# A change to a kernel

A Trainium2 kernel in raw Bass. Each change is traced through the code before it is run; then its result is given, and at the end why.

## The inputs

From the reference program:

~~~python
kernel_name = 'mk_prb_d1_jaxref_r8_dca872'
_drawn_inputs = setup_inputs
def setup_inputs(seed: int=0):
    np.random.seed(seed)
    _w = jnp.asarray
    def _L0_attn_setup():
        import jax, jax.numpy as jnp
        import numpy as np
        EMB = 128
        HEADS = 16
        HEAD_SIZE = EMB // HEADS
        B, T = (2, 256)
        key = jax.random.key(seed)
        k1, k2, k3 = jax.random.split(key, 3)
        x = jax.random.normal(k1, (B, T, EMB), dtype=jnp.float32)
        w_qkv = jax.random.normal(k2, (EMB, 3 * EMB), dtype=jnp.float32) * EMB ** (-0.5)
        w_proj = jax.random.normal(k3, (EMB, EMB), dtype=jnp.float32) * EMB ** (-0.5)
        b_proj = jnp.zeros((EMB,), dtype=jnp.float32)
        return {'x': x, 'w_qkv': w_qkv, 'w_proj': w_proj, 'b_proj': b_proj}
    _L0_attn_in = _L0_attn_setup()
    def _L0_ffn_setup():
        import jax, jax.numpy as jnp
        import numpy as np
        HIDDEN = 128
        INTER = 512
        N_EXPERTS = 8
        TOP_K = 2
        INIT_STD = 0.02
        key = jax.random.key(seed)
        ks = jax.random.split(key, 6)
        x = jax.random.normal(ks[0], (2, 128, HIDDEN), dtype=jnp.float32)
        Wg = jax.random.normal(ks[1], (N_EXPERTS, HIDDEN), dtype=jnp.float32) * INIT_STD
        W1 = jax.random.normal(ks[2], (N_EXPERTS, HIDDEN, INTER), dtype=jnp.float32) * INIT_STD
        b1 = jnp.zeros((N_EXPERTS, INTER), dtype=jnp.float32)
        W2 = jax.random.normal(ks[3], (N_EXPERTS, INTER, HIDDEN), dtype=jnp.float32) * INIT_STD
        b2 = jnp.zeros((N_EXPERTS, HIDDEN), dtype=jnp.float32)
        return {'x': x, 'Wg': Wg, 'W1': W1, 'b1': b1, 'W2': W2, 'b2': b2}
    _L0_ffn_in = _L0_ffn_setup()
    _d = {'L0_attn_x': _L0_attn_in['x'], 'L0_attn_w_qkv': _L0_attn_in['w_qkv'], 'L0_attn_w_proj': _L0_attn_in['w_proj'], 'L0_attn_b_proj': _L0_attn_in['b_proj'], 'L0_ffn_Wg': _L0_ffn_in['Wg'], 'L0_ffn_W1': _L0_ffn_in['W1'], 'L0_ffn_b1': _L0_ffn_in['b1'], 'L0_ffn_W2': _L0_ffn_in['W2'], 'L0_ffn_b2': _L0_ffn_in['b2']}
    _x0 = _d['L0_attn_x']
    _d['L0_attn_x'] = jax.random.normal(jax.random.fold_in(jax.random.key(seed), 1), (4, 1024, 128), dtype=_x0.dtype)
    del _x0
    return _d
def setup_inputs(seed=0):
    import zlib
    import numpy as np
    out = dict(_drawn_inputs(seed))
    spreads = {'L0_attn_b_proj': (0.0, 0.1), 'L0_ffn_b1': (0.0, 0.483), 'L0_ffn_b2': (0.0, 0.1)}
    factors = {}
    for name, (base, spread) in spreads.items():
        noise = np.random.default_rng([zlib.crc32(name.encode()), seed]).standard_normal(out[name].shape)
        drawn = base * np.exp(spread * noise) if base else spread * noise
        out[name] = jnp.asarray(drawn.astype(out[name].dtype))
    for name, factor in factors.items():
        out[name] = (out[name] * factor).astype(out[name].dtype)
    return out
~~~

## The kernel

This version passes the check below. Parts that the changes do not touch are left out, as marked.

~~~python
from contextlib import ExitStack
import concourse.bass as bass
import numpy as np
from concourse import mybir
F32 = mybir.dt.float32
F32R = mybir.dt.float32r
BF16 = mybir.dt.bfloat16
I32 = mybir.dt.int32
ACT = mybir.ActivationFunctionType
ALU = mybir.AluOpType
AX = mybir.AxisListType
B, T, C = 4, 1024, 128
TOK = B * T
P = 128
NT = TOK // P
TPB = T // P
H, D = 16, 8
HG = 4
G4 = H // HG
UNITS = B * G4
E, I = 8, 512
CH = I // P
W = 512
EPS = 1e-5
SCALE = float(D) ** -0.5
LOW = -3.0e38
MASKED = -1.0e30
BK = 256
TOPK = 2
NBLK = (TOPK * TOK - E) // BK + E
GB = 4
FILL = 384
SLOTS = NBLK * BK
XW = C + 1
SPARE = 6
BACK = TOPK * TOK + SPARE * P
THR = TOK // BK
VD = D + 1
VPAD = 32
K_ID, K_MASK, K_U, K_ONE = 0, P, P + W, 2 * P + W
K_RANK = 3 * P + W
K_THR = K_RANK + E
K_LOWER = K_THR + THR
K_BLK = K_LOWER + E * E
K_DEST = K_BLK + NBLK
CONSTS = K_DEST + TOPK * NT + SPARE
SUB = []
for c_, j_ in ((0, 0), (1, 0), (1, 4)):
    if c_ and not j_:
        SUB += [(1, [(j, W, W, 0)]) for j in range(4)]
    else:
        SUB += [(c_, [(j_, P * j_, W, 0)]), (c_, [(j_ + 1, P * j_ + P, 3 * P, 0), (j_ + 3, P * j_ + 3 * P, P, 3 * P)]),
                (c_, [(j_ + 2, P * j_ + 2 * P, 2 * P, 0)])]
NS = len(SUB)
COLS = [sum(x[2] for x in pieces) for c, pieces in SUB]
DIAG = [s for s, (c, pieces) in enumerate(SUB) if pieces[0][1] == P * pieces[0][0]]
SECOND = 3
MAXES = [[(0, 0, P, 0), (2, 0, 3 * P, 0)], [(3, 0, W, 0)], [(1, 0, 2 * P, 0), (5, W, 2 * P, 0)]] + \
        [[(i, 0, W, 1)] for i in range(4, TPB)] + [[(4, W, P, 0), (6, W, 3 * P, 0)], [(7, W, W, 0)]]
NM = HG * len(MAXES)
HALF_M = HG * 3
EARLY_M = 18
FFN_UNIT = list(range(3, UNITS - 1))
GROUP_OF = {u: f for f, u in enumerate(FFN_UNIT)}
NGRP = len(FFN_UNIT)
FIRST = [NBLK * f // NGRP for f in range(NGRP + 1)]
VG_TILES = [[TPB * b + t for t in x] for b in range(B) for x in ((0, 1, 2), (3, 4, 5), (6, 7))]
NORM_TILES = [range(0, 4), range(4, 8)] + [range(TPB * b, TPB * b + TPB) for b in range(1, B)]
PIECES = 13
CLEAR_FROM, CLEAR_UNTIL = (1, 0), (3, SECOND)
SCATTER_FROM, SCATTER_STEPS = 9, 20
VECTOR_NORMS = 3
BESIDE_M = 3
ROUTE = 12
def scatters_in(n, s):
    return CLEAR_FROM <= (n, s) < CLEAR_UNTIL
def blocks_of(f):
    return range(FIRST[f], FIRST[f + 1])
def uses(f, i):
    return sum(FIRST[g + 1] - FIRST[g] > i for g in range(f + 1))
def user_before(f, i):
    for g in range(f - 1, -1, -1):
        if FIRST[g + 1] - FIRST[g] > i:
            return g, FIRST[g] + i
    return None
def sent(lane, f):
    return len(range(lane, BK // P * FIRST[f], SPARE))
def half_of(f, i):
    return [b for b in blocks_of(f) if (b - FIRST[f]) // 2 == i]
def maxima():
    return [("max", n, m) for n in range(UNITS) for m in range(NM)]
def with_negations(group):
    return list(group) + [("negate", x[1], int(x[2] == NM - 1)) for x in group if x[2] in (HALF_M - 1, NM - 1)]
def setup_parts():
    parts = [("stats", 0), ("stats", 1), ("weights",), ("norm", 0), ("norm", 1), ("warm", -1, -3, 11)]
    parts += [("xt", 0), ("warm", -1, -2, 3), ("xt", 1)]
    parts += [("qk", 0, j, c) for c in range(2) for j in range(2)]
    parts += [("relay", 0)] + [("fetch", e) for e in range(E)] + [("relay", 1)]
    parts += [("vg", 0), ("stats", 2), ("vg", 1), ("vg", 2), ("stats", 3), ("norm", 2), ("norm", 3)]
    parts.append(("warm", -1, 0, 6))
    early = maxima()[:EARLY_M]
    for i, x in enumerate(early):
        parts.extend(AHEAD.get(i, []))
        parts.extend(with_negations([x]))
        if i + 1 == HALF_M + 1:
            parts.append(("rows", 0, 0))
    parts.extend(AHEAD[EARLY_M])
    return parts
AHEAD = {0: [("xt", 2)], 2: [("xt", 3)], 4: [("stats", 4), ("norm", 4), ("vg", 3)], 6: [("vg", 4)], 7: [("vg", 5)],
         8: [("xt", 4)], 10: [("xt", 5)], 12: [("vg", 6)], 13: [("vg", 7)], 14: [("vg", 8)], 16: [("xt", 6)],
         EARLY_M: [("xt", 7), ("vg", 9), ("vg", 10), ("vg", 11)]}
BESIDE = {
    (0, 0): [("relay", 2), ("w1", 0), ("clear", 0), ("clear", 1)],
    (0, 1): [("route", 0), ("route", 1), ("w1", 1), ("clear", 2), ("clear", 3)],
    (0, 2): [("route", 2), ("route", 3), ("w1", 2), ("w1_out", 0), ("clear", 4), ("clear", 5)],
    (0, 3): [("route", 4), ("gate",), ("prefix",), ("w1", 3), ("w1_out", 1), ("clear", 6), ("clear", 7)],
    (0, 4): [("route", 5), ("route", 6), ("w1_out", 2), ("clear", 8), ("clear", 9)],
    (0, 5): [("route", 7), ("route", 8), ("w1_out", 3), ("clear", 10), ("clear", 11)],
    (0, 6): [("route", 9), ("route", 10), ("w1", 4), ("clear", 12)],
    (0, 7): [("route", 11), ("w1", 5), ("w1_out", 4)],
    (0, 8): [("w1", 6), ("w1_out", 5)],
    (0, 9): [("w1", 7), ("w1_out", 6)],
    (1, 0): [("w1_out", 7), ("bias_out",)],
}
def row_phase(n, s, maxima):
    low, high = [x for x in maxima if x[2] % HG < 2], [x for x in maxima if x[2] % HG >= 2]
    first = [(low, 1), (high, 0)] if len(low) >= len(high) else [(high, 0), (low, 1)]
    parts = []
    for beside, half in first:
        parts += beside[:1] + [("scores", n, s, half)] + beside[1:]
    return parts
def counts(n):
    if n in GROUP_OF and GROUP_OF[n] > 0:
        rest = NM - BESIDE_M * len(blocks_of(GROUP_OF[n]))
        return [rest * (i + 1) // NS - rest * i // NS for i in range(NS)]
    first = [9, 9] if n == 0 else [5, 4]
    rest = 0 if n == UNITS - 1 else 27 - (BESIDE_M * len(blocks_of(0)) if n == FFN_UNIT[0] else 0)
    return first + [rest * (i + 1) // 8 - rest * i // 8 for i in range(8)]
def unit_parts(n, stream):
    parts, f, nf = [], GROUP_OF.get(n), GROUP_OF.get(n + 1)
    late_rows = []
    def take(count):
        group = with_negations([next(stream) for _ in range(count)])
        late_rows.extend(("rows",) + x[1:] for x in group if x[0] == "negate")
        return group
    def late_values():
        if n > 0:
            parts.extend([("values", n - 1, NS - 1), ("evacuate", n - 1, 1)])
    if n >= 1 and n + 2 < UNITS:
        parts.append(("relay", n + 2))
    if f:
        for b in blocks_of(f):
            parts.append(("hidden", f, b))
            if b - FIRST[f] == 1:
                late_values()
            parts.extend(take(BESIDE_M))
        if f + 1 < NGRP:
            parts.append(("load_up", f + 1))
    subs = [(b, u) for b in blocks_of(f) for u in range(BK // P)] if f is not None else []
    step_of = [6, 6, 7, 7, 8, 8] if f == 0 else list(range(2, 8)) if len(subs) == 6 else list(range(1, 9))
    for s in range(NS):
        due, late_rows[:] = list(late_rows), []
        group = take(counts(n)[s])
        parts.append(("step", n, s))
        only = [x for x in group if x[0] == "max"]
        parts.extend(row_phase(n, s, only[:4]))
        parts.extend(x for x in group if x not in only[:4])
        if s == 0 and not f:
            late_values()
        if nf and s in (8, 9):
            parts.append(("rows_in", nf, s - 8))
        if s > 0:
            parts.append(("values", n, s - 1))
        parts.extend(due)
        parts.extend(BESIDE.get((n, s), []))
        if s == 1 and n > 0:
            parts.append(("turn", n - 1, 1))
        parts.extend(("send", f) + x for x, at in zip(subs, step_of) if at == s - 1)
        parts.extend(("down", f) + x for x, at in zip(subs, step_of) if at == s)
        if s == SECOND:
            parts.append(("evacuate", n, 0))
        if s == 3 and n % G4 == 0 and n > 0:
            parts.append(("columns", n // G4 - 1, 1))
        if s == 5:
            parts.append(("turn", n, 0))
        if s in (4, 6) and (n == 6 or (n % G4 == 0 and n > G4)):
            parts.append(("project", 0 if n == 6 else n // G4 - 1, s // 2 - 2))
        if s in (2, 3, 4, 5) and n % G4 == 1 and n // G4 + 1 < B:
            parts.append(("qk", n // G4 + 1, s % 2, s // 2 - 1))
        if s == 7 and n % G4 == G4 - 1:
            parts.append(("columns", n // G4, 0))
        if s == NS - 1 and n == UNITS - 1:
            parts.append(("project", B - 1, 0))
        if (n, s) in ((2, 3), (2, 7)):
            parts.append(("load_up", 0) if s == 3 else ("load_down", 0))
        if f == 0 and s == 2:
            parts.append(("load_rows", 0))
        if f == 0 and s in (3, 5, 7, 8):
            parts.append(("reload", (3, 5, 7, 8).index(s)))
        if f == 0 and s in (4, 5):
            parts.append(("rows_in", 0, s - 4))
        if f == 0 and s == 5:
            for b in blocks_of(0):
                parts.append(("hidden", 0, b))
                parts.extend(take(BESIDE_M))
            parts.append(("load_up", 1))
        if s == (9 if f == 0 else 8) and f is not None and f + 1 < NGRP:
            parts.append(("load_down", f + 1))
        if nf and s == 6:
            parts.append(("load_rows", nf))
        step = NS * n + s - SCATTER_FROM
        if 0 <= step < SCATTER_STEPS:
            parts.extend([("scatter", 0, 0)] * (TOPK * NT * (step + 1) // SCATTER_STEPS - TOPK * NT * step // SCATTER_STEPS))
        if n == UNITS - 1 and s in (0, 2):
            parts.extend(("fetch_back", b) for b in range(B) if (b > 0) == (s > 0))
        if n == UNITS - 1 and s in (2, 4, 6, 8):
            b = (2, 4, 6, 8).index(s)
            parts.append(("combine", b))
            if b < B - 1:
                parts.append(("store", b, 0))
    parts.extend(late_rows)
    return parts
def aim(n, s):
    if (n, s) == (0, 0):
        return 0
    return 2900 if n in GROUP_OF else 3300 if n == UNITS - 1 else 4000
def array_use(part):
    what = part[0]
    if what == "scores":
        return COLS[part[2]] // 2
    if what == "values":
        return 4 * COLS[part[2]]
    if what == "max":
        return W // 4
    return {"turn": 1024, "xt": 1024, "columns": 1024, "rows_in": 1024, "project": 2048, "down": 2048, "rows": 256,
            "qk": 3 * W, "vg": 9 * (C + E), "hidden": 12 * BK}.get(what, 0)
def fill(parts):
    out = []
    for i, x in enumerate(parts):
        if x[0] != "step":
            out.append(x)
            continue
        end = next((j for j in range(i + 1, len(parts)) if parts[j][0] == "step" or parts[j][0] == "hidden"), len(parts))
        n, s = x[1:]
        short = aim(n, s) - sum(array_use(y) for y in parts[i:end])
        if short > 0:
            out.append(("warm", n, s, -(-short // FILL)))
    return out
def schedule():
    parts, stream = setup_parts(), iter(maxima()[EARLY_M:])
    for n in range(UNITS):
        parts += unit_parts(n, stream)
    n = UNITS - 1
    parts += [("store", B - 1, 0), ("values", n, NS - 1), ("warm", n, NS, 4), ("evacuate", n, 1), ("turn", n, 1),
              ("warm", n, NS + 1, 4), ("columns", B - 1, 1), ("warm", n, NS + 2, 3), ("project", B - 1, 1),
              ("store", B - 1, 1)]
    parts = fill(parts)
    scatters = iter([(t, k) for k in range(TOPK) for t in range(NT)])
    return [("scatter",) + next(scatters) if x[0] == "scatter" else x for x in parts]
SCHED = schedule()
FREES = {"xt": "D", "qk": "D", "vg": "A", "max": "D", "prefix": "D", "rows": "A", "turn": "D", "columns": "A",
         "project": "D", "rows_in": "D", "down": "D"}
AUX = [x for x in SCHED if x[0] in FREES]
AUXI = {x: i for i, x in enumerate(AUX)}
NEXT_AUX = {x: next((y for y in SCHED[i:] if y[0] in FREES), None) for i, x in enumerate(SCHED) if x[0] == "warm"}
D_AFTER = {x: sum(FREES[y[0]] == "D" for y in AUX[:i + 1]) for i, x in enumerate(AUX)}
A_AFTER = {x: sum(FREES[y[0]] == "A" for y in AUX[:i + 1]) for i, x in enumerate(AUX)}
PAIRS = [x for x in SCHED if x[0] in ("scores", "hidden")]
PAIRI = {x: i for i, x in enumerate(PAIRS)}
HIGH = {x: i for i, x in enumerate(x for x in SCHED if x[0] in ("xt", "qk", "rows_in"))}
NORMS = {x: i for i, x in enumerate(x for x in SCHED if x[0] == "norm")}
STATS = {x: i for i, x in enumerate(x for x in SCHED if x[0] == "stats")}
XT = {x: i for i, x in enumerate(x for x in SCHED if x[0] == "xt")}
VALS = {x: i for i, x in enumerate(x for x in SCHED if x[0] == "values")}
EVAC = {x: i for i, x in enumerate(x for x in SCHED if x[0] == "evacuate")}
SELS = {x: i for i, x in enumerate(x for x in SCHED if x[0] == "scores" and x[2] in DIAG and not scatters_in(*x[1:3]))}
CLEARS = {x: i for i, x in enumerate(x for x in SCHED if x[0] == "scores" and x[2] in DIAG and scatters_in(*x[1:3]))}
TURNS = {x: i for i, x in enumerate(x for x in SCHED if x[0] == "turn")}
PROJ = {x: i for i, x in enumerate(x for x in SCHED if x[0] == "project")}
ROWS = {x: i for i, x in enumerate(x for x in SCHED if x[0] == "rows")}
RELAYS = [x for x in SCHED if x[0] == "relay"]
LAST_MAX = {(n, c): max(D_AFTER["max", n, m] for m in (range(HALF_M) if c == 0 else range(HALF_M, NM)))
            for n in range(UNITS) for c in range(2)}
PACED = {x: [y for y in SCHED[:i] if y[0] == "scores"][-1] for i, x in enumerate(SCHED)
         if x[0] == "scatter" and any(y[0] == "scores" for y in SCHED[:i])}
def both(table, n, s):
    return max(table["scores", n, s, half] for half in range(2)) + 1
def norm_of(r):
    return next(i for i, tiles in enumerate(NORM_TILES) if 4 * r in tiles)
def relays(n):
    return 16 * (6 + 7 * (n // 3))
def wait(eng, sem, value):
    if value > 0:
        eng.wait_ge(sem, value)
def bcast(ap, n):
    return ap.unsqueeze(len(ap.shape)).to_broadcast([*ap.shape, n])
def mid(ap, n):
    return ap.unsqueeze(1).to_broadcast([ap.shape[0], n, ap.shape[1]])
def layer_kernel(nc, x, w_qkv, w_proj, b_proj, Wg, W1, b1, W2, b2, consts, out):
    ctx = ExitStack()
    with ctx:
        def sb(name, shape, dt=F32):
            return ctx.enter_context(nc.sbuf_tensor(name, shape, dt))
        def sem(name):
            return ctx.enter_context(nc.semaphore(name))
# ... lines 306 to 310 left out
        blk_no = cst[0:1, K_BLK:K_BLK + NBLK]
        dest = [cst[:, K_DEST + NT * k:K_DEST + NT * k + NT] for k in range(TOPK)]
        spare = cst[:, K_DEST + TOPK * NT:K_DEST + TOPK * NT + SPARE]
        wall = sb("wall", [P, 3 * C + E])
        wh, wl = sb("wh", [P, 3 * C + E], F32R), sb("wl", [P, 3 * C + E], F32R)
        wp = sb("wp", [P, C])
        smallT, b2sum = sb("smallT", [P, 72]), sb("b2sum", [P, C])
        b1T, wgT = smallT[:, 0:32], smallT[:, 64:72]
        xrow = sb("xrow", [P, NT, XW])
        xn = xrow[:, :, 0:C]
        xh, xl = sb("xh", [P, TOK], F32R), sb("xl", [P, TOK], F32R)
# ... lines 322 to 325 left out
        zero = cmask[:, 0:C]
        v = sb("v", [P, NT * H * VD + VPAD])
        probs = sb("probs", [P, 2, HG, W])
        maxes, mrow = sb("maxes", [P, TPB, 2, HG]), sb("mrow", [P, 4, HG])
# ... lines 330 to 341 left out
        eb = sb("eb", [1, NBLK], I32)
        r12, posi = (wall[:, TOPK * NT * i:TOPK * NT * (i + 1)].rearrange("p (k t) -> p k t", k=TOPK) for i in range(2))
        posi = posi.bitcast(I32)
        w1_in = hid[:, :, :, :].rearrange("p a b c -> p (a b c)").rearrange("p (e i) -> p e i", i=I)
# ... lines 346 to 352 left out
        def gtile(i):
            return tmp[:, i * NT * E:(i + 1) * NT * E].rearrange("p (t e) -> p t e", e=E)
        norms = tmp[:, 6 * NT * E:]
        stats, meanvar = (norms[:, a * NT:(a + k) * NT].rearrange("p (t s) -> p t s", s=k) for a, k in ((0, 6), (6, 2)))
        rstd, veps = norms[:, 8 * NT:9 * NT], norms[:, 9 * NT:10 * NT]
        logits, eq, first1, rest, first2, slotv = (gtile(i) for i in range(6))
        scan = [attnT[:, 416 * i:416 * i + 416].rearrange("p (t e) -> p t e", e=E) for i in range(2)]
# ... lines 360 to 367 left out
        sc = [ctx.enter_context(nc.psum_tensor(f"sc{i}", [P, 2, W], F32)) for i in range(2)]
        aux = [ctx.enter_context(nc.psum_tensor(f"aux{i}", [P, W], F32)) for i in range(3)]
        ov = ctx.enter_context(nc.psum_tensor("ov", [P, W], F32))
        w1_scr = nc.dram_tensor("w1_scr", [E, P, 2 * I], F32, kind="Internal").ap()
        b1_scr = nc.dram_tensor("b1_scr", [P, E, CH], F32, kind="Internal").ap()
        b2_scr = nc.dram_tensor("b2_scr", [E, C], F32, kind="Internal").ap()
        xs = nc.dram_tensor("xs", [SLOTS, XW], F32, kind="Internal").ap()
        ys = nc.dram_tensor("ys", [BACK, C], F32, kind="Internal").ap()
        x_v = x.rearrange("b (t p) c -> p b t c", p=P)
        out_v = out.rearrange("b (t p) c -> p b t c", p=P)
        x_loaded = [sem(f"x_loaded{i}") for i in range(len(NORM_TILES))]
        c_loaded, s_loaded, w_loaded = sem("c_loaded"), sem("s_loaded"), sem("w_loaded")
        w1_loaded, p_loaded, b_stored, xs_zero = sem("w1_loaded"), sem("p_loaded"), sem("b_stored"), sem("xs_zero")
        b_loaded, b_summed = sem("b_loaded"), sem("b_summed")
        chain, small_zero, smallT_ready, smallT_done = sem("chain"), sem("small_zero"), sem("smallT_ready"), sem("smallT_done")
        pchain, mv_ready, rstd_ready = sem("pchain"), sem("mv_ready"), sem("rstd_ready")
        xn_ready = [sem(f"xn_ready{i}") for i in range(len(NORM_TILES))]
        wall_ready, wh_done, wl_done = sem("wall_ready"), sem("wh_done"), sem("wl_done")
        w1h_done, w1l_done, w1_stored = sem("w1h_done"), sem("w1l_done"), sem("w1_stored")
        zeroed, zrow_zero, v_ones = sem("zeroed"), sem("zrow_zero"), sem("v_ones")
        cnt_ready, dlt_ready, ex_ready, slots_ready = sem("cnt_ready"), sem("dlt_ready"), sem("ex_ready"), sem("slots_ready")
        scattered, reloaded, gathered = sem("scattered"), [sem(f"reloaded{b}") for b in range(B)], [sem(f"gathered{b}") for b in range(B)]
        relayed = [sem(f"relayed{i}") for i in range(3)]
        aux_ready, aux_d, aux_a, high_done = sem("aux_ready"), sem("aux_d"), sem("aux_a"), sem("high_done")
# ... lines 392 to 400 left out
        def bank(part):
            return aux[AUXI[part] % 3]
        def pair(part):
            return sc[PAIRI[part] % 2]
        @block.sync
        def _(sp):
            for i, tiles in enumerate(NORM_TILES):
                t0, m = tiles[0], len(tiles)
                sp.dma_start(xn[:, t0:t0 + m, :], x_v[:, t0 // TPB, t0 % TPB:t0 % TPB + m]).then_inc(x_loaded[i], 16)
                if i == 1:
# ... lines 411 to 417 left out
            for part in SCHED:
                what = part[0]
                if what == "relay":
                    n = part[1]
                    i, rows = n % 3, slice(32 * (n % G4), 32 * (n % G4) + 32)
                    if n < 3:
                        sp.wait_ge(zeroed, 7)
                    else:
                        sp.wait_ge(sc_ready, both(PAIRI, n - 3, NS - 1))
                    if n % G4 == 0:
# ... lines 428 to 460 left out
                elif what == "reload":
                    b = part[1]
                    if b == 0:
                        sp.wait_ge(scattered, 16 * TOPK * NT)
                    sp.dma_start(res[:, TPB * b:TPB * b + TPB, :], x_v[:, b]).then_inc(reloaded[b], 16)
                elif what == "load_rows":
                    f = part[1]
                    if f == 0:
                        sp.wait_ge(scattered, 16 * TOPK * NT)
                    else:
                        sp.wait_ge(aux_ready, AUXI["rows_in", f - 1, 1] + 1)
                        sp.wait_ge(back_ready, f)
                    sp.dma_start(xsin[:, 0:2 * len(blocks_of(f)), :],
                                 xs[BK * FIRST[f]:BK * FIRST[f + 1]].rearrange("(t p) c -> p t c", p=P)) \
                        .then_inc(rows_loaded, 16)
# ... lines 476 to 505 left out
                    sp.wait_ge(aux_ready, AUXI["qk", B - 1, 1, 1] + 1)
                    rows = ys[TOPK * T * b:TOPK * T * (b + 1)].rearrange("(t p k) c -> k p t c", p=P, k=TOPK)
                    for k in range(TOPK):
                        sp.dma_start(yg[k][:, TPB * b:TPB * b + TPB, :], rows[k]).then_inc(gathered[b], 16)
                elif what == "store":
                    b, c = part[1:]
                    tiles = range(TPB) if b < B - 1 else range(4 * c, 4 * c + 4)
                    if b < B - 1:
                        sp.wait_ge(comb2_done, b + 1)
                    else:
                        sp.wait_ge(aux_d, D_AFTER["project", b, c])
                    t0, m = tiles[0], len(tiles)
                    sp.dma_start(out_v[:, b, t0:t0 + m], res[:, TPB * b + t0:TPB * b + t0 + m, :]).then_inc(stored, 16)
            sp.wait_ge(stored, 16 * (B + 1))
        @block.gpsimd
        def _(pool):
            nc.gpsimd.memset(small, 0.0).then_inc(small_zero, 1)
            nc.gpsimd.memset(half_[:, :], -0.5).then_inc(pchain, 1)
            for i in range(3):
                nc.gpsimd.memset(kT[i][:, :].bitcast(F32), 1.0).then_inc(zeroed, 1)
            for i in range(3):
                nc.gpsimd.memset(qT[i][:, :].bitcast(F32), 0.0).then_inc(zeroed, 1)
            nc.gpsimd.memset(mneg[:, :, :, :], 0.0).then_inc(zeroed, 1)
            chains = 1
            for part in SCHED:
                what = part[0]
                if what == "stats":
                    i = part[1]
                    t = slice(NORM_TILES[i][0], NORM_TILES[i][-1] + 1)
                    pool.wait_ge(mv_ready, i + 1)
                    nc.gpsimd.tensor_scalar(veps[:, t], meanvar[:, t, 1], EPS, None, ALU.add).then_inc(pchain, 1)
                    chains += 1
                    pool.wait_ge(pchain, chains)
                    nc.gpsimd.tensor_tensor(rstd[:, t], veps[:, t], half_[:, 0:len(NORM_TILES[i])], ALU.pow) \
                        .then_inc(rstd_ready, 1)
                elif what == "norm" and part[1] >= VECTOR_NORMS:
                    i = part[1]
                    pool.wait_ge(rstd_ready, i + 1)
                    for t in NORM_TILES[i]:
                        last_ = nc.gpsimd.tensor_scalar(xn[:, t, :], xn[:, t, :], meanvar[:, t, 0:1], rstd[:, t:t + 1],
                                                        ALU.subtract, ALU.mult)
                        if t % 4 == 3:
                            last_.then_inc(xn_ready[i], 1)
                elif what == "weights":
                    pool.wait_ge(wh_done, 1)
                    nc.gpsimd.tensor_tensor(wl[:, :], wall[:, :], wh[:, :].bitcast(F32), ALU.subtract).then_inc(wl_done, 1)
                    pool.wait_ge(b_loaded, 32)
                    nc.gpsimd.tensor_tensor(b2s, b2s, bps, ALU.add).then_inc(b_summed, 1)
                    nc.gpsimd.memset(zrow[:, :, 0:C], 0.0).then_inc(zrow_zero, 1)
                    pool.wait_ge(c_loaded, 16)
                    nc.gpsimd.tensor_copy(zrow[:, :, C], spare).then_inc(dest_set, 1)
                    nc.gpsimd.tensor_copy(xrow[:, :, C], dest[0]).then_inc(dest_set, 1)
                elif what == "w1":
                    e = part[1]
                    pool.wait_ge(w1h_done, e + 1)
                    nc.gpsimd.tensor_tensor(w1b[e % GB][:, 1, :], w1_in[:, e, :], w1b[e % GB][:, 0, :].bitcast(F32),
                                            ALU.subtract).then_inc(w1l_done, 1)
                elif what == "scatter":
                    t, k = part[1:]
                    if part in PACED:
                        pool.wait_ge(sc_done, PAIRI[PACED[part]] + 1)
                    if (t, k) == (0, 0):
                        pool.wait_ge(slots_ready, 1)
                        for i, tiles in enumerate(NORM_TILES):
                            pool.wait_ge(xn_ready[i], len(tiles) // 4)
                        pool.wait_ge(xs_zero, 16 * PIECES)
                    if (t, k) == (0, 1):
                        pool.wait_ge(scattered, 16 * NT)
                        nc.gpsimd.tensor_copy(xrow[:, :, C], dest[1]).then_inc(dest_set, 1)
                        pool.wait_ge(dest_set, 3)
                    nc.gpsimd.indirect_dma_start(
                        out=xs[:, :], out_offset=bass.IndirectOffsetOnAxis(ap=posi[:, k, t:t + 1], axis=0),
                        in_=xrow[:, t, :], in_offset=None).then_inc(scattered, 16)
                elif part in SELS:
                    s, half = part[2:]
                    pool.wait_ge(sc_done, PAIRI[part] + 1)
                    for _, _, _, at in SUB[s][1]:
                        block_ = probs[:, s % 2, 2 * half:2 * half + 2, at:at + P]
                        last_ = nc.gpsimd.affine_select(out=block_, in_=block_, compare_op=ALU.is_ge, fill=0.0, base=0,
                                                        pattern=[[0, 2], [1, P]], channel_multiplier=-1)
                    last_.then_inc(sel_done, 1)
                elif what == "rows_in" and part[2] == 1:
                    f = part[1]
                    subs = BK // P * len(blocks_of(f))
                    pool.wait_ge(rows_loaded, 16 * (f + 1))
                    nc.gpsimd.tensor_copy(back[:, f % 2, 0:subs], xsin[:, 0:subs, C]).then_inc(back_ready, 1)
                elif what == "send":
                    f, b, u = part[1:]
                    i = BK // P * (b - FIRST[f]) + u
                    pool.wait_ge(back_ready, f + 1)
                    pool.wait_ge(aux_d, D_AFTER["down", f, b, u])
                    lane, turn_ = (BK // P * b + u) % SPARE, (BK // P * b + u) // SPARE
                    wait(pool, returned[lane], 16 * turn_)
                    nc.gpsimd.indirect_dma_start(
                        out=ys[:, :], out_offset=bass.IndirectOffsetOnAxis(ap=back[:, f % 2, i:i + 1], axis=0),
                        in_=ysb[:, i, :], in_offset=None).then_inc(returned[lane], 16)
        @block.scalar
        def _(act):
            act.dma_start(cst[:, :], consts).then_inc(c_loaded, 16)
            act.wait_ge(small_zero, 1)
            act.dma_start(small[0:32, :], b1.rearrange("e (c p) -> (e c) p", p=P)).then_inc(s_loaded, 16)
            act.dma_start(small[64:72, :], Wg).then_inc(s_loaded, 16)
            act.wait_ge(zeroed, 1)
            one = kT[0][:, 0:1].bitcast(F32)
            nc.scalar.copy(v[:, :], one.to_broadcast([P, NT * H * VD + VPAD])).then_inc(v_ones, 1)
            for part in SCHED:
                what = part[0]
                if part == ("relay", 0):
                    act.wait_ge(zeroed, 7)
                    act.wait_ge(aux_d, D_AFTER["qk", 0, 1, 1])
                    for r in range(3):
                        act.dma_start(qT[0][r:P:4, :].bitcast(F32), (kqh, kqh, kql)[r][0:32, 1, :].bitcast(F32)) \
                            .then_inc(relayed[0], 16)
                elif what == "weights":
                    act.wait_ge(wall_ready, 1)
                    nc.scalar.copy(wh[:, :], wall[:, :]).then_inc(wh_done, 1)
                elif what == "xt":
                    r = part[1]
                    act.wait_ge(aux_ready, AUXI[part] + 1)
                    nc.scalar.copy(xh[:, W * r:W * r + W], bank(part)[:, :]).then_inc(high_done, 1)
                elif what == "qk":
                    b, j, c = part[1:]
                    act.wait_ge(aux_ready, AUXI[part] + 1)
                    if b > 0:
                        act.wait_ge(relayed[(G4 * b - 1) % 3], relays(G4 * b - 1))
                    nc.scalar.copy(kqh[:, j, W * c:W * c + W], bank(part)[:, :]).then_inc(high_done, 1)
                elif what == "vg":
                    tiles = VG_TILES[part[1]]
                    t0, m = tiles[0], len(tiles)
                    act.wait_ge(aux_ready, AUXI[part] + 1)
                    if t0 == 0:
                        act.wait_ge(v_ones, 1)
                    src = bank(part)[:, 0:(C + E) * m].rearrange("p (t n) -> p t n", t=m)
                    dst = v[:, H * VD * t0:H * VD * (t0 + m)].rearrange("p (t h d) -> p t h d", h=H, d=VD)
                    nc.scalar.copy(dst[:, :, :, 0:D], src[:, :, 0:C].rearrange("p t (h d) -> p t h d", d=D))
                    nc.scalar.copy(logits[:, t0:t0 + m, :], src[:, :, C:C + E]).then_inc(aux_a, 1)
                elif what == "w1":
                    e = part[1]
                    if e == 0:
                        act.wait_ge(w1_loaded, 16 * E)
                    if e >= GB:
# ... lines 647 to 651 left out
                elif what == "rows":
                    act.wait_ge(aux_ready, AUXI[part] + 1)
                    i = ROWS[part]
                    for c in range(2):
                        before = sum(1 for x, k in ROWS.items() if k < i and x[2] == c)
                        wait(act, rows_set[c], 16 * before)
                    nc.scalar.copy(mT[:, :].bitcast(F32R), bank(part)[:, 0:P]).then_inc(aux_a, 1)
# ... lines 659 to 668 left out
                elif what == "hidden":
# ... lines 670 to 673 left out
                    if user_before(f, i):
                        act.wait_ge(aux_ready, AUXI[("down",) + user_before(f, i) + (1,)] + 1)
                    else:
                        act.wait_ge(w1l_done, E)
                    for ch in range(CH):
# ... lines 679 to 682 left out
                elif what == "evacuate":
                    n, c = part[1:]
                    act.wait_ge(pv_done, VALS["values", n, SECOND - 1 if c == 0 else NS - 1] + 1)
                    if (n, c) == (0, 0):
                        act.wait_ge(b_summed, 1)
                    if ("turn", n - 1, c) in TURNS:
                        act.wait_ge(aux_ready, AUXI["turn", n - 1, c] + 1)
                    nc.scalar.copy(ot[:, c, :], ov[:, :]).then_inc(ot_evac, 1)
                elif what == "rows_in":
                    f, i = part[1:]
                    cols = BK * len(half_of(f, i))
                    act.wait_ge(aux_ready, AUXI[part] + 1)
                    if f > 0:
# ... lines 696 to 702 left out
        def _(pe):
            def aux_free(part):
                i = AUXI[part] - 3
                if i >= 0:
                    if FREES[AUX[i][0]] == "D":
                        pe.wait_ge(aux_d, D_AFTER[AUX[i]])
                    else:
                        pe.wait_ge(aux_a, A_AFTER[AUX[i]])
            def split_product(out_, wh_, wl_, mh, ml):
                nc.tensor.matmul(out_, wh_, mh, start=True, stop=False)
                nc.tensor.matmul(out_, wh_, ml, start=False, stop=False)
                return nc.tensor.matmul(out_, wl_, mh, start=False, stop=True)
            def split_tokens(dst, tok):
                nc.tensor.matmul(dst, xh[:, tok], wh[:, 2 * C:3 * C + E], start=True, stop=False)
                nc.tensor.matmul(dst, xh[:, tok], wl[:, 2 * C:3 * C + E], start=False, stop=False)
                return nc.tensor.matmul(dst, xl[:, tok], wh[:, 2 * C:3 * C + E], start=False, stop=True)
# ... lines 719 to 721 left out
            for part in SCHED:
# ... lines 723 to 777 left out
                elif what == "values":
                    n, s = part[1:]
                    c, pieces = SUB[s]
                    if pieces[0][0] == 0 and ("evacuate", n - 1 + c, 1 - c) in EVAC:
                        pe.wait_ge(ot_evac, EVAC["evacuate", n - 1 + c, 1 - c] + 1)
                    if s in DIAG and scatters_in(n, s):
                        pe.wait_ge(cleared, both(CLEARS, n, s))
                    elif s in DIAG:
                        pe.wait_ge(sel_done, both(SELS, n, s))
                    else:
                        pe.wait_ge(sc_done, both(PAIRI, n, s))
                    for j, q, cols, at in pieces:
# ... lines 790 to 795 left out
                elif what == "warm":
                    unit = NEXT_AUX[part]
                    if unit:
                        aux_free(unit)
                        src = kT[0] if part[2] < 0 else wh
                        if part[2] == -3:
                            pe.wait_ge(zeroed, 1)
# ... lines 803 to 817 left out
                elif what == "project":
# ... lines 819 to 826 left out
                    last_.then_inc(aux_ready, 1)
                elif what == "rows_in":
                    f, i = part[1:]
                    pe.wait_ge(rows_loaded, 16 * (f + 1))
                    for t in range(BK // P * len(half_of(f, i))):
                        last_ = nc.tensor.transpose(bank(part)[:, P * t:P * t + P], xsin[:, GB * i + t, 0:C], ident)
                    last_.then_inc(aux_ready, 1)
                elif what == "hidden":
# ... lines 835 to 837 left out
                    pe.wait_ge(up_loaded[i], 16 * uses(f, i))
                    pe.wait_ge(aux_d, D_AFTER["rows_in", f, i // 2])
                    cols = slice(BK * i, BK * i + BK)
                    for ch in range(CH):
# ... lines 842 to 855 left out
        def _(dve):
            links = [0]
            def link(ins):
                links[0] += 1
                ins.then_inc(chain, 1)
                dve.wait_ge(chain, links[0])
            def best(top, rank, values_):
                link(nc.vector.reduce_max(top, values_, axis=AX.X))
                link(nc.vector.tensor_tensor(eq, values_, bcast(top, E), ALU.is_equal))
                link(nc.vector.tensor_tensor(eq, eq, mid(rank8, NT), ALU.mult))
                link(nc.vector.reduce_max(rank, eq, axis=AX.X))
            def route(step):
                pre, tot = cnts[:, 0:E], cnts[:, E:2 * E]
                if step == 0:
                    dve.wait_ge(aux_a, A_AFTER["vg", len(VG_TILES) - 1])
                    nc.vector.memset(scan[0], 0.0)
                    link(nc.vector.memset(scan[1], 0.0))
# ... lines 873 to 880 left out
                elif step == 4:
                    link(nc.vector.tensor_tensor(first2, eq, bcast(c2, E), ALU.is_equal))
                    nc.vector.tensor_tensor(dlt, top2, top1, ALU.subtract).then_inc(dlt_ready, 1)
                    sel = scan[0][:, 17:17 + NT, :]
                    link(nc.vector.tensor_tensor(sel, first1, first2, ALU.add))
                    nc.vector.reduce_sum(cnt8, sel.rearrange("p t e -> p e t"), axis=AX.X).then_inc(cnt_ready, 1)
# ... lines 887 to 896 left out
                elif step in (6, 7, 8):
                    for i in ((0, 1), (2, 3), (4,))[step - 6]:
                        src, dst, d = scan[i % 2], scan[1 - i % 2], 2 ** i
                        link(nc.vector.tensor_tensor(dst[:, 16:16 + NT, :], src[:, 16:16 + NT, :],
                                                     src[:, 16 - d:16 - d + NT, :], ALU.add))
                    if step == 8:
                        link(nc.vector.tensor_tensor(slotv, scan[1][:, 16:16 + NT, :], mid(basep, NT), ALU.add))
                elif step in (9, 10):
                    link(nc.vector.tensor_tensor(eq, (first1, first2)[step - 9], slotv, ALU.mult))
                    link(nc.vector.reduce_sum(pos, eq, axis=AX.X))
                    link(nc.vector.tensor_copy(posi[:, step - 9, :], pos))
                else:
                    link(nc.vector.tensor_tensor(ebc, bcast(blk_no, E), mid(cuminc[0:1, :], NBLK), ALU.is_ge))
                    link(nc.vector.reduce_sum(ebf, ebc, axis=AX.X))
# ... lines 911 to 916 left out
            def low_part(part, dst, high, cols):
                dve.wait_ge(high_done, HIGH[part] + 1)
                nc.vector.tensor_tensor(dst, bank(part)[:, 0:cols], high.bitcast(F32), ALU.subtract).then_inc(aux_d, 1)
            def negated_maxima(n, c):
                i = 2 * n + c
                dve.wait_ge(aux_d, LAST_MAX[n, c])
                wait(dve, aux_ready, AUXI["rows", n, 0] + 1 if c else (AUXI["rows", n - 1, 1] + 1 if n else 0))
                nc.vector.reduce_max(mrow[:, :, :], maxes[:, 4 * c:4 * c + 4].rearrange("p t s h -> p t h s"),
                                     axis=AX.X).then_inc(mrow_done, 1)
# ... lines 926 to 933 left out
            for part in SCHED:
# ... lines 935 to 944 left out
                elif what == "weights":
# ... lines 946 to 951 left out
                    nc.vector.tensor_copy(wall[:, 3 * C:3 * C + E], wgT).then_inc(wall_ready, 1)
                elif what == "norm" and part[1] < VECTOR_NORMS:
                    i = part[1]
                    dve.wait_ge(mv_ready, i + 1)
# ... lines 956 to 968 left out
                elif what == "max":
# ... lines 970 to 973 left out
                    for i, _, cols, slot in MAXES[s]:
                        dst, src = maxes[:, i, slot, h:h + 1], bank(part)[:, at:at + cols]
                        if slot:
                            last_ = nc.vector.reduce_max(dst, src, axis=AX.X)
                        else:
                            last_ = nc.vector.tensor_tensor_reduce(out=junk[:, AUXI[part] % 3, at:at + cols], in0=src,
                                                                   in1=cmask[:, W - cols:W], scale=1.0, scalar=LOW,
# ... lines 981 to 1006 left out
                elif what == "project":
# ... lines 1008 to 1013 left out
                    nc.vector.tensor_tensor(dst, bank(part)[:, :].rearrange("p (t c) -> p t c", c=C), dst,
                                            ALU.add).then_inc(aux_d, 1)
                elif what == "rows_in":
                    f, i = part[1:]
                    cols = BK * len(half_of(f, i))
                    low_part(part, xsl[:, W * i:W * i + cols], xsh[:, W * i:W * i + cols], cols)
                elif what == "down":
                    f, b, u = part[1:]
                    i = b - FIRST[f]
                    dve.wait_ge(aux_ready, AUXI[part] + 1)
                    if i == 0 and u == 0:
                        for lane in range(SPARE):
                            wait(dve, returned[lane], 16 * sent(lane, f))
                    nc.vector.tensor_tensor(ysb[:, BK // P * i + u, :], bank(part)[:, 0:C], bias[i][:, CH:CH + C],
                                            ALU.add).then_inc(aux_d, 1)
                elif what == "combine":
                    b = part[1]
                    dve.wait_ge(gathered[b], 16 * TOPK)
                    if b < B - 1:
                        dve.wait_ge(aux_d, D_AFTER["project", b, 1])
                    else:
                        dve.wait_ge(reloaded[b], 16)
                    for k in range(TOPK):
# ... lines 1037 to 1043 left out
_INS = ["L0_attn_x", "L0_attn_w_qkv", "L0_attn_w_proj", "L0_attn_b_proj", "L0_ffn_Wg", "L0_ffn_W1", "L0_ffn_b1",
        "L0_ffn_W2", "L0_ffn_b2"]
def shape_constants():
# ... lines 1047 to 1055 left out
    for k in range(TOPK):
        c[:, K_DEST + NT * k:K_DEST + NT * k + NT] = TOPK * (P * np.arange(NT)[None, :] + np.arange(P)[:, None]) + k
    c[:, K_DEST + TOPK * NT:] = TOPK * TOK + P * np.arange(SPARE)[None, :] + np.arange(P)[:, None]
    return c
def kernel(**inputs):
# ... lines 1061 to 1064 left out
    for name in _INS:
        a = np.ascontiguousarray(inputs[name])
        arrays[f"in_{name}"] = a
        args.append(nc.dram_tensor(f"in_{name}", a.shape, mybir.dt.from_np(a.dtype), kind="ExternalInput").ap())
    arrays["shape_consts"] = shape_constants()
    args.append(nc.dram_tensor("shape_consts", (P, CONSTS), F32, kind="ExternalInput").ap())
    args.append(nc.dram_tensor("out_0", (B, T, C), F32, kind="ExternalOutput").ap())
# ... lines 1072 to 1075 left out
~~~

## The check

Each version is built for the chip and then run in the instruction-level simulator with its race detector on. The run must end, and the outputs must be finite and agree with the reference within bounds. A version can fail by a data race, a semaphore race, a deadlock, NaN or inf, wrong values, a read of memory that it has not written, or a refusal by the build. The simulator fills memory that was never written with NaN and refuses most reads of bytes that still belong to an earlier tile.

## Change 1, to the kernel above

~~~diff
--- before.py
+++ after.py
@@ -69,6 +69,7 @@
 PIECES = 13
 CLEAR_FROM, CLEAR_UNTIL = (1, 0), (3, SECOND)
 SCATTER_FROM, SCATTER_STEPS = 9, 20
+BURST = 5
 VECTOR_NORMS = 3
 BESIDE_M = 3
 ROUTE = 12
@@ -157,7 +158,7 @@
         if f + 1 < NGRP:
             parts.append(("load_up", f + 1))
     subs = [(b, u) for b in blocks_of(f) for u in range(BK // P)] if f is not None else []
-    step_of = [6, 6, 7, 7, 8, 8] if f == 0 else list(range(2, 8)) if len(subs) == 6 else list(range(1, 9))
+    step_of = [7, 7, 7, 8, 8, 8] if f == 0 else list(range(2, 8)) if len(subs) == 6 else list(range(1, 9))
     for s in range(NS):
         due, late_rows[:] = list(late_rows), []
         group = take(counts(n)[s])
@@ -193,13 +194,13 @@
             parts.append(("project", B - 1, 0))
         if (n, s) in ((2, 3), (2, 7)):
             parts.append(("load_up", 0) if s == 3 else ("load_down", 0))
-        if f == 0 and s == 2:
+        if f == 0 and s == 3:
             parts.append(("load_rows", 0))
         if f == 0 and s in (3, 5, 7, 8):
             parts.append(("reload", (3, 5, 7, 8).index(s)))
-        if f == 0 and s in (4, 5):
-            parts.append(("rows_in", 0, s - 4))
-        if f == 0 and s == 5:
+        if f == 0 and s in (5, 6):
+            parts.append(("rows_in", 0, s - 5))
+        if f == 0 and s == 6:
             for b in blocks_of(0):
                 parts.append(("hidden", 0, b))
                 parts.extend(take(BESIDE_M))
@@ -573,6 +574,8 @@
                         pool.wait_ge(scattered, 16 * NT)
                         nc.gpsimd.tensor_copy(xrow[:, :, C], dest[1]).then_inc(dest_set, 1)
                         pool.wait_ge(dest_set, 3)
+                    if (NT * k + t) % BURST == 0 and NT * k + t > 0:
+                        pool.wait_ge(scattered, 16 * (NT * k + t))
                     nc.gpsimd.indirect_dma_start(
                         out=xs[:, :], out_offset=bass.IndirectOffsetOnAxis(ap=posi[:, k, t:t + 1], axis=0),
                         in_=xrow[:, t, :], in_offset=None).then_inc(scattered, 16)
~~~

### Trace

1. Hunks in order.
 - `BURST = 5` is a new module constant.
 - `step_of` for `f == 0` becomes `[7, 7, 7, 8, 8, 8]`. It places `down` (aux banks, `ysb`, `aux_d`) and `send` (`back`, `ys`, `returned`).
 - `("load_rows", 0)` moves from s=2 to s=3 of unit 3 (`xsin`, `rows_loaded`).
 - `rows_in` of group 0 moves from s=4,5 to s=5,6 (aux banks, `xsh`/`xsl`, `back`). `hidden` of group 0, its maxima and `load_up 1` move from s=5 to s=6 (sc pairs, `hid`).
 - On the pool queue, a wait on `scattered` is added before every fifth scatter.

2. Sizes. NBLK = (8192-8)//256 + 8 = 31 + 8 = 39. `FFN_UNIT` is 3..14, so NGRP = 12. FIRST[0] = 0, FIRST[1] = 39//12 = 3, FIRST[2] = 6. Group 0 has 3 blocks and 6 subs, so six entries in `step_of` match and `zip` drops nothing. SUB has 3+4+3 entries, so NS = 10. A `down` with at=8 gives its `send` at s=9, the last step, so every send is emitted.

3. Is each `down` of group 0 after its `hidden`? Within a step, `send` and `down` are appended before the `hidden` code. Hidden is at s=6 and the first down at s=7: (0,0), (0,1), (1,0). At s=8 come (1,1), (2,0), (2,1). The name `("down", f, b, u)` stays unique. The ordering holds with one step of distance, as s=5/s=6 had.

4. Does `rows_in` index 0 or 1 get the right argument? `s - 5` for s in (5, 6) gives 0 and 1. PE hidden waits `aux_d` at `D_AFTER["rows_in", f, i // 2]`: blocks 0,1 need rows_in 0 and block 2 needs rows_in 1. At s=6 the `rows_in` part is appended before the hidden loop, so both precede it on PE, ACT and DVE. This closes.

5. Load of `xsin` for group 0. SP waits `scattered` for 16 * 64 = 1024, then loads. In unit 3, s=3, `load_rows` precedes `reload 0`, which waits for the same value. PE rows_in waits `rows_loaded` 16, at s=5. The scatters run at steps 10n+s-9 in 0..19, that is (0,9) to (2,8), all earlier on the pool queue. Nothing in the printed scatter waits depends on a unit-3 part.

6. Could group 1's load overwrite `xsin` too early, now that rows_in(0,1) sits in the same step? `nf = 1` in unit 3, so `("load_rows", 1)` is at s=6, appended after the hidden loop and `load_up 1`. SP does `wait_ge(aux_ready, AUXI["rows_in", 0, 1] + 1)` and `wait_ge(back_ready, 1)`. The first covers the PE transposes, the second the pool copy of column C into `back`. Both reads are complete before the DMA. Neither wait can hang: the pool's rows_in part at s=6 waits only `rows_loaded` 16, issued at s=3. `load_up 1` stands ahead of it on SP; its waits are left out, but it still follows hidden 0 in the schedule.

7. `rows_in` of group 1 at s=8,9 writes `xsh` again, ACT having an `if f > 0` wait in left-out lines. Hidden 0 at s=6 precedes it in the order of PE. DVE writes `xsl` only after `high_done` from that ACT copy. `HIGH` is built from SCHED, so its numbers follow the move: rows_in 0,0 / 0,1 / 1,0 / 1,1 in sequence, with no qk in unit 3.

8. Maxima stream. NM = 4*9 = 36 and HALF_M = 12. Unit 3 spends 5+4 to finish unit 3's own, then 18 over eight steps: 2,2,2,3,2,2,2,3, with 9 taken beside hidden. The total of 27 is unchanged. Through s=5 nine of unit 4 are taken. Step 6 takes m=9,10, then the hidden loop starts at m=11, where the `negate` for half 0 arises. Does its `rows` part get lost? `late_rows` is emptied at the start of s=6 and then filled by the hidden takes, so `due` at s=7 holds `("rows", 4, 0)`. The second negate, m=35, comes in unit 4 and waits `aux_ready` for rows(4,0), already scheduled. The order of the stream itself does not change, so overwrites of `maxes` keep their sequence.

9. Bank rotation. `AUXI`, `D_AFTER`, `A_AFTER` and `PAIRI` all come from SCHED. `aux_free` waits on the release of part index-3, always an earlier part. `pair(part)` takes `PAIRI % 2`, and hidden now sits between scores of s=6 and s=7. The three hidden parts shift parity from that point for every engine alike. The PE and ACT wait lines for pairs are partly left out; the printed ones, `both(PAIRI, ...)`, use the table. `fill` cuts its segment at a hidden, giving at most one `warm` per step, so names stay unique.

10. Sends. Pool waits `back_ready` 1 (s=6) and `aux_d` of the down, then `returned[lane]` with turn 0 for b*2+u in 0..5: six distinct lanes, one each. DVE at the first down of group 1 (unit 4, s=2) waits `16 * sent(lane, 1)`, where range(lane, 6, 6) has length 1, so 16. All six sends are in unit 3, s=8 and 9, ahead of that. `ysb` is thus not rewritten under a DMA. Does a DVE wait loop back? Pool's sends need downs of group 0 only, so no cycle forms.

11. The new wait. Index NT*k + t matches the iteration of `scatters` (k outer, t inner). At index 5: five DMAs issued, wait 80. Index 30: wait 480. Index 32: the old wait of 512 and the `dest_set` wait; 32 % 5 = 2, so nothing is added. Index 35: wait 560. Index 60: wait 960. Can other increments meet such a value? At each wait exactly index DMAs have been issued, so the value is the full total and no partial count of a later DMA can fill it. This agrees with the Trainium skill's "DMA: Bandwidth & Descriptors", which says only the full increment shows that the data landed, and that intermediate values do not. SP's waits at 1024 are likewise totals.

12. Could the pool's blocking close a cycle? The DMAs awaited have all been issued on this same queue and depend on nothing further. Parts behind them, such as affine selects, only come later. Unit 1 to (3,2) uses `cleared` instead of `sel_done` for diagonal steps, so PE does not depend on these selects there. The last scatter, at (2,8), precedes the selects of (3,3).

13. Loads at the end of the unit. `load_down 1` stays at s=9, after the downs of s=8. Group 1's hidden is at the start of unit 4. `reload` steps are unchanged, and reload 0 keeps its wait. The left-out aliasing of `xsin` and `res` cannot be checked; moving the load later on the same queue, still ahead of `reload 0`, adds no earlier write.

14. Weighing. No fault emerged. The riskiest access is the overwrite of `xsin` by `load_rows 1` in the same step as rows_in(0,1). It is closed by `sp.wait_ge(aux_ready, AUXI["rows_in", f - 1, 1] + 1)` with `sp.wait_ge(back_ready, f)`. Remaining doubt lies in left-out pair and `load_up` waits. The forecast is that the version passes.

Verdict before the run: it passes the check (chance of passing: 91 in 100).

### Result

The version passed the check. It also gave the right result on a Trainium2 chip.

## Why change 1 passed

A near version deadlocked:

~~~text
DeadlockException: Deadlock detected!
simulate(): machine quiescent with 6 timeline(s) still parked — deadlock:
  Core 0: PL waits for DVE, DVE waits for PL.
  Core 0: PL is stuck at I-2044 (EventSemaphore, just before kernel.py:602): aux_d (Sem152) is 223 and must be >= 224. DVE I-10946 (TensorTensor, kernel.py:1030) would add 1, but comes 1 instruction after I-10945, where DVE is stuck; 519 more instructions would add to it.
  Core 0: DVE is stuck at I-10945 (EventSemaphore, just before kernel.py:1030): returned4 (Sem182) is 0 and must be >= 16. PL I-2075 (DMACopy, kernel.py:602) would add 16, but comes 16 instructions after I-2044, where PL is stuck; 11 more instructions would add to it.
[cut]
~~~

From that version to this one:

~~~diff
--- before.py
+++ after.py
@@ -159,5 +159,5 @@
             parts.append(("load_up", f + 1))
     subs = [(b, u) for b in blocks_of(f) for u in range(BK // P)] if f is not None else []
-    step_of = [7, 7, 8, 8, 9, 9] if f == 0 else list(range(2, 8)) if len(subs) == 6 else list(range(1, 9))
+    step_of = [7, 7, 7, 8, 8, 8] if f == 0 else list(range(2, 8)) if len(subs) == 6 else list(range(1, 9))
     for s in range(NS):
         due, late_rows[:] = list(late_rows), []
~~~

The weak place is the last `send` of group 0. `unit_parts` emits a send where `at == s - 1`, and `s` runs over `range(NS)` with `NS` = 10, so an entry of 9 would need s=10 and its send is never scheduled. `[7, 7, 7, 8, 8, 8]` keeps every send at s=8 or s=9.

The near version had `[7, 7, 8, 8, 9, 9]`. Subs 4 and 5, both of block 2, got a `down` at s=9 but no `send`. Before the first `down` of group 1, DVE waits on `16 * sent(lane, f)`. `sent` counts from `FIRST`, not from emitted sends, so lanes 4 and 5 owe 16 each. The message shows this: `returned4` is 0 and must be >= 16. Pool is parked in front of a send, on `aux_d` >= 224, which the `down` right behind the DVE wait would give. The next lane-4 DMA, I-2075, stands 16 instructions behind Pool's own wait; it is likely the send of sub 10 in group 1. This closes the cycle.

The deciding rule comes from the code and the message confirms it: each DMA that a counted wait assumes must be emitted. The moved parts hold as well, and so do the `BURST` waits, the latter since each new wait equals the total already issued on that queue.

The trace in hindsight. Step 2 decided it: "A `down` with at=8 gives its `send` at s=9, the last step, so every send is emitted". Step 10 tied this to the 16 owed per lane. One false step: step 12, "precedes the selects of (3,3)". `DIAG` is 0, 1, 2, 7, 8, 9, and s=0 to 2 of unit 3 are cleared ones, so the next selects are at (3,7); the conclusion stands. Steps 6, 7, 9 and 13 leaned on left-out lines for `load_up`, the `xsh` reuse, the pair waits and the aliasing of `xsin` and `res`. The passing check and the right result on the chip turned up no fault there. Step 14 named the `xsin` overwrite as the riskiest place, while the near version broke at the sends.

To carry over. When a schedule table moves work to later steps and a partner part is emitted one step after it, check that the largest entry plus one still lies inside the loop, and that waits computed from a formula count only parts really emitted.
